# A change to a kernel

A Trainium2 kernel in raw Bass. Each change is traced through the code before it is run; then its result is given, and at the end why.

## The inputs

From the reference program:

~~~python
kernel_name = 'mk_gnn_preln_d2_gnn_r8_747c07'
~~~

The reference program's inputs, by name, type and shape:

~~~text
x: float32 [12500, 64]
src: int32 [200000]
dst: int32 [200000]
edge_attr_64: float32 [200000, 64]
L0_gnn_W_l: float32 [64, 256]
L0_gnn_b_l: float32 [256]
L0_gnn_W_r: float32 [64, 256]
L0_gnn_b_r: float32 [256]
L0_gnn_W_e: float32 [64, 256]
L0_gnn_att: float32 [4, 64]
L0_gnn_bias: float32 [64]
L0_gnn_gamma: float32 [64]
L0_gnn_beta: float32 [64]
L1_gnn_w_l: float32 [64, 64]
L1_gnn_w_r: float32 [64, 64]
L1_gnn_b: float32 [64]
~~~

## The kernel

This version passes the check below. Parts that the changes do not touch are left out, as marked.

~~~python
import numpy as np
N, E, F, H = 12500, 200000, 64, 4
NB = 98
NP = NB * 128
NT = 1563
NS = 1664
G = 128
NIT = NS // G
NHALF = NS // 16
WC = 66
MC = H * WC
AC = 329
CH = NS * 128 // 32
BIGNEG = -1.0e30
def build(nc, x, src_t, dst_t, dfirst, ea, w_l, b_l, w_r, b_r, w_e, rep, bias, v_l, v_r, cst, trow, out):
    import concourse.bass as bass
    from concourse import mybir
    f32, bf16, i32 = mybir.dt.float32, mybir.dt.bfloat16, mybir.dt.int32
    ALU, ACT, AX = mybir.AluOpType, mybir.ActivationFunctionType, mybir.AxisListType
    ds = bass.ds
    V, A, P, Q, S = nc.vector, nc.scalar, nc.tensor, nc.gpsimd, nc.sync
    def sb(name, shape, dt=f32):
        return nc.alloc_sbuf_tensor(name, shape, dt).ap()
    def dram(name, shape, dt=f32):
        return nc.dram_tensor(name, shape, dt, kind="Internal").ap()
    BIG = sb("BIG", [128, 26000 + NS * 4])
    AL = sb("AL", [128, NS * 4])
    LM = BIG[:, 26000:26000 + NS * 4]
    X0, SCR = BIG[:, 0:NB * F], BIG[:, NB * F:2 * NB * F]
    def tab(k):
        return BIG[:, 2 * NB * F + 16 + k * NS:2 * NB * F + 16 + (k + 1) * NS]
    X = AL[:, 0:NB * F]
    C = sb("C", [128, 128 + 128 + 13 + 2 + 13])
    ident, iota, sidx, padm = C[:, 0:128], C[:, 128:256], C[:, 256:269], C[:, 269:270]
    pidx, below = C[:, 270:271], C[:, 271:284]
    ring2 = BIG[:, NB * MC:NB * MC + 4096].rearrange("p (s t f) -> p s t f", t=2, f=F)
    sT1 = BIG[:, NB * MC + 4096:NB * MC + 4096 + NS + 64].bitcast(i32)
    R = sb("R", [128, 16, AC])
    Rf = R.rearrange("p s c -> p (s c)")
    Wr = Rf[:, 0:2 * MC].rearrange("p (t c) -> p t c", c=MC)
    Wz = sb("Wz", [128, MC])
    Wzs = sb("Wzs", [128, MC])
    Wb = BIG[0:1, 32070:32070 + 2 * MC].rearrange("p (t c) -> p t c", c=MC)
    a8 = sb("a8", [128, MC])
    REP = sb("REP", [128, 256 + 192])
    Wl2 = sb("Wl2", [128, 2, F])
    allone = sb("allone", [128, 128])
    ones = allone[0:1, :]
    ZR = sb("ZR", [128, 4096])
    zall = ZR[:, 0:2048].rearrange("p (s t f) -> p s t f", t=2, f=F)
    zring = ZR.rearrange("p (s t f) -> p s t f", t=2, f=F)
    zo = Rf[:, 528:1040].rearrange("p (t c) -> p t c", c=256)
    tmp = sb("tmp", [128, MC])
    oh = ZR[:, 2048:4096].rearrange("p (q s n) -> p q s n", q=4, n=128)
    mS = sb("mS", [128, 4, 16], i32)
    mR = sb("mR", [128, 4, 16])
    alq = sb("alq", [128, 2, 64])
    lmS = sb("lmS", [128, 4, 64])
    sm = sb("sm", [128, 17, NB])
    bT = sm.rearrange("p k b -> p (k b)")[0:1, 0:NS].bitcast(i32)
    sc2 = sb("sc2", [128, 3])
    rc = sb("rc", [128, NB])
    rbf_ = Rf[:, 1040:1040 + 12 * AC]
    rb = rbf_.rearrange("p (s c) -> p s c", c=AC)
    rB = rbf_[:, 0:2048].bitcast(bf16).rearrange("p (h s e) -> p h s e", h=2, e=128)
    ohT = rbf_[:, 2048:3072].rearrange("p (q s n) -> p q s n", q=2, n=128)
    hw = rbf_[:, 0:2048].rearrange("p (g h f) -> p g h f", h=4, f=F)
    PS = nc.alloc_psum_tensor("PS", [128, 8, 512], f32).ap()
    hD = dram("hD", [NP, F])
    h2D = dram("h2D", [NP, F])
    keyD = dram("keyD", [1, NS * 128 + 2])
    relF = dram("relF", [128, NS + 32])
    relD = dram("relD", [NHALF + 1, 16 * 128], bf16)
    tabD = dram("tabD", [3, NS], i32)
    zD = dram("zD", [NS // 4, 128, 8 * F])
    lmD = dram("lmD", [128, (NHALF + 2) * 64])
    class Tick:
        def __init__(self, name):
            self.s, self.n = nc.alloc_semaphore(name), 0
        def on(self, ins, k=1):
            ins.then_inc(self.s, k)
            self.n += k
            return ins
        def wait(self, *engines):
            for e in engines:
                e.wait_ge(self.s, self.n)
    class Flow:
        def __init__(self, name):
            self.s, self.n, self.eng = nc.alloc_semaphore(name), 0, None
        def take(self, eng, k=1):
            assert self.eng in (None, eng)
            self.eng = eng
            self.n += k
            eng.wait_ge(self.s, self.n)
        def close(self):
            if self.n:
                self.eng.wait_ge(self.s, self.n).then_inc(self.s, -self.n)
            self.n, self.eng = 0, None
    def take1(eng, sem):
        eng.wait_ge(sem, 1).then_inc(sem, -1)
    def close(*flows):
        for f in flows:
            f.close()
    sv, sa, sp, sg = Tick("sv"), Tick("sa"), Tick("sp"), Tick("sg")
    nsem = [0]
    def dsem():
        nsem[0] += 1
        return Tick(f"d{nsem[0]}")
    def dma(eng, o, i, t):
        t.on(eng.dma_start(o, i), 16)
    def v(ins):
        sv.on(ins)
        sv.wait(V)
    def barrier():
        nc.all_engine_barrier()
    def bc(ap, shape):
        return ap.to_broadcast(shape)
    dW, dC, dX, dT = dsem(), dsem(), dsem(), dsem()
    X03, X3 = (t.rearrange("p (b f) -> p b f", f=F) for t in (X0, X))
    dF, TR = tab(0)[0:1, 0:NT].bitcast(i32), tab(1)[0:1, 0:NT]
    dma(A, dF, dfirst, dT)
    dma(S, TR, trow, dT)
    dma(A, C, cst, dC)
    dma(A, X03, x.rearrange("(b p) f -> p b f", p=128), dX)
    def by_head(t, rows):
        return t[rows, :].rearrange("p (h c) -> p h c", c=WC)
    Wz4 = by_head(Wz, slice(0, 128))
    Wr4 = Wr.rearrange("p t (h c) -> p t h c", c=WC)
# ... lines 129 to 142 left out
    ONE = tab(5)[:, 0:225]
    sg.on(Q.memset(ONE, 1.0))
    sg.on(Q.memset(a84[:, :, 64:65], 1.0))
    sg.on(Q.memset(a84[:, :, 65:66], -1.0))
    sg.on(Q.memset(sT1[:, NS:NS + 64], 0))
    pad = sc2[0:1, 2:3]
    sg.on(Q.memset(pad, -5.0))
    dK = dsem()
    sg.wait(S)
    dma(S, keyD[:, 0:1], pad, dK)
    dma(S, keyD[:, NS * 128 + 1:NS * 128 + 2], pad, dK)
    CMP = tab(4)[:, 0:225]
    dT.wait(V)
    dC.wait(V, P, A)
    prow, fbi = tab(3)[0:1, 0:NT], tab(2)[0:1, 0:NT].bitcast(i32)
    v(V.tensor_scalar(fbi, dF, 7, None, ALU.arith_shift_right))
    v(V.tensor_tensor(prow, fbi, TR, ALU.add))
# ... lines 160 to 162 left out
    TB = PS[:, 0:4, :].rearrange("p k c -> p (k c)")
    for c in range(4):
        w = min(512, NT - 512 * c)
        sp.on(P.matmul(TB[:, 512 * c:512 * c + w], ones, prow[:, 512 * c:512 * c + w], start=True, stop=True))
    sp.wait(V)
    sg.wait(V)
    cnt, bst, b128, eoff, bcl = (sm[:, i, 0:13] for i in range(11, 16))
    for k in range(13):
        lo, hi = max(0, 128 * k - 97), min(NT, 128 * k + 128)
        sv.on(V.scalar_tensor_tensor(CMP[:, 0:hi - lo], TB[:, lo:hi], sidx[:, k:k + 1], ONE[:, 0:hi - lo],
                                     ALU.is_le, ALU.mult, accum_out=cnt[:, k:k + 1]))
        sv.wait(V)
    v(V.tensor_tensor(cnt, cnt, below, ALU.add))
    tI, tI3, slot = sb("tI", [128, 3, 13], i32), sb("tI3", [128, 13], i32), sm[:, 6, 0:13]
    v(V.tensor_copy(tI[:, 0, :], cnt))
    sv.wait(Q)
    dGs, dG, dB = dsem(), dsem(), dsem()
    sI = tab(6).bitcast(i32).rearrange("p (k e) -> p k e", e=128)
    dI = tab(7).bitcast(i32).rearrange("p (k e) -> p k e", e=128)
    for o, t, d in ((sI, src_t, dGs), (dI, dst_t, dG)):
        for k in range(13):
            d.on(Q.indirect_dma_start(o[:, k, :], None, t, bass.IndirectOffsetOnAxis(tI[:, 0, k:k + 1], 0)), 16)
    v(V.tensor_tensor(bst, sidx, cnt, ALU.subtract))
    v(V.tensor_scalar(b128, bst, 128.0, None, ALU.mult))
    v(V.tensor_scalar(bcl, bst, float(NB - 1), None, ALU.min))
    v(V.tensor_scalar(eoff, cnt, 128.0, None, ALU.mult))
    v(V.tensor_copy(tI[:, 1, :], bcl))
# ... lines 190 to 194 left out
    sv.wait(S)
    with nc.allow_non_contiguous_dma(reason="three small tables, once"):
        for r, t in enumerate((tI[:, 1, :], tI[:, 2, :], tI3)):
            dma(S, tabD[r, :].rearrange("(k p) -> p k", p=128), t, dB)
    dB.wait(S)
    halves = slice(0, NB // 2), slice(NB // 2, NB)
    def squared(to, frm):
        sv.wait(A)
        sa.on(A.activation(to, frm, ACT.Square))
        return sa.n
    def layernorm_relu(xin, hout, s3, t0, to, t):
        mean, var, rstd = sm[:, t0, :], sm[:, t0 + 1, :], sm[:, t0 + 2, :]
        to, full, there = to.rearrange("(b p) f -> p b f", p=128), [128, NB // 2, F], []
        for b in halves:
            v(V.tensor_reduce(mean[:, b], xin[:, b], AX.X, ALU.add))
            v(V.tensor_scalar(mean[:, b], mean[:, b], 1.0 / F, None, ALU.mult))
            v(V.tensor_tensor(hout[:, b], xin[:, b], bc(mean[:, b].unsqueeze(2), full), ALU.subtract))
            there.append(squared(s3[:, b], hout[:, b]))
        for k, b in enumerate(halves):
# ... lines 214 to 224 left out
            dma(S, to[:, b], hout[:, b], t)
    dX.wait(V)
    H0 = AL[:, 0:NB * F]
    H03 = H0.rearrange("p (b f) -> p b f", f=F)
    dH = dsem()
    layernorm_relu(X03, H03, SCR.rearrange("p (b f) -> p b f", f=F), 8, hD, dH)
    SF = tab(5)
    dGs.wait(A)
    sv.wait(A)
    sa.on(A.copy(SF, tab(6).bitcast(i32)))
    sa.wait(P)
    for k in range(13):
        sp.on(P.transpose(PS[:, 4 + k // 4, (k % 4) * 128:(k % 4) * 128 + 128], SF[:, k * 128:k * 128 + 128], ident))
    sp.wait(A)
    sg.wait(A)
    for q in range(4):
        w = min(512, NS - 512 * q)
        sa.on(A.copy(sT1[:, 512 * q:512 * q + w], PS[:, 4 + q, 0:w]))
    sa.wait(A, P)
    i1_rdy = Flow("i1_rdy")
    for half in range(4):
        A.copy(mS[:, half, :], sT1[:, 16 * half:16 * half + 16]).then_inc(i1_rdy.s, 1)
    dW.wait(V, P)
    sg.wait(V)
    lin = sm[:, 5, 0:4]
    prod = tmp[:, 0:256].rearrange("p (h f) -> p h f", f=F)
    attv = REP[:, 0:256].rearrange("p (h f) -> p h f", f=F)
    def extend(w4, n):
        v(V.tensor_tensor(prod[n], w4[:, :, 0:F], attv[n], ALU.mult))
        v(V.tensor_reduce(lin[n], prod[n], AX.X, ALU.add))
        v(V.tensor_scalar(w4[:, :, 64], lin[n], 0.2, None, ALU.mult))
        v(V.tensor_scalar(w4[:, :, 65], lin[n], -0.2, None, ALU.mult))
    v(V.tensor_scalar(a84[:, :, 0:F], attv, 0.8, None, ALU.mult))
    v(V.tensor_tensor(Wb4[:, 0, :, 0:F], Wb4[:, 0, :, 0:F], Wb4[:, 1, :, 0:F], ALU.add))
    extend(Wz4, slice(0, 128))
    for t in range(2):
        extend(Wr4[64 * t:64 * t + 64, t], slice(64 * t, 64 * t + 64))
    extend(Wb4[:, 0, :, :], slice(0, 1))
    v(V.tensor_copy(Wzs, Wz))
    v(V.tensor_tensor(Wzs[0:64, :], Wzs[0:64, :], Wr[0:64, 0, :], ALU.add))
    v(V.tensor_scalar(Wl2, Wl2, 0.25, None, ALU.mult))
    sv.wait(P)
    sp.on(P.matmul(PS[:, 4, 0:MC], ones, Wb[:, 0, :], start=True, stop=True))
    sp.wait(V)
    v(V.tensor_copy(tmp, PS[:, 4, 0:MC]))
    dG.wait(V)
    DFf, RELf, V1, V2, MR = tab(1), tab(2), tab(3), tab(4), tab(6)
    RB = tab(0)[:, 0:NS // 2].bitcast(bf16)
    REL, DF = (t.rearrange("p (k e) -> p k e", e=128) for t in (RELf, DFf))
    v(V.tensor_copy(DFf, tab(7).bitcast(i32)))
    for k in range(13):
        sv.on(V.tensor_scalar(REL[:, k, :], DF[:, k, :], b128[:, k:k + 1], None, ALU.subtract))
    sv.wait(V, P)
    for k in range(13):
        sp.on(P.transpose(PS[:, k // 4, (k % 4) * 128:(k % 4) * 128 + 128], RELf[:, k * 128:k * 128 + 128], ident))
    v(V.tensor_copy(RB, RELf))
    sv.wait(S)
    dM, dRD = dsem(), dsem()
    dma(S, relD[0:NHALF].rearrange("(k a) (b e) -> (a b) k e", a=8, e=128), RB.rearrange("p (k e) -> p k e", e=128), dRD)
    dma(S, relD[NHALF:NHALF + 1].rearrange("a (b e) -> (a b) e", e=128), RB[0:16, 0:128], dRD)
    v(V.tensor_scalar(V1, RELf, 0.0, None, ALU.is_ge))
    v(V.scalar_tensor_tensor(V2, RELf, 127.0, V1, ALU.is_le, ALU.mult))
    v(V.scalar_tensor_tensor(V1, DFf, 1.0, V2, ALU.add, ALU.mult))
    v(V.tensor_scalar(V2, V1, -1.0, None, ALU.add))
    sv.wait(S)
    dma(S, keyD[:, 1:1 + NS * 128].rearrange("o (k p e) -> (o p) k e", p=128, e=128),
        V2.rearrange("p (k e) -> p k e", e=128), dK)
    sp.wait(V)
    sa.wait(V)
    for q in range(4):
        w = min(512, NS - 512 * q)
        sv.on(V.tensor_copy(MR[:, 512 * q:512 * q + w], PS[:, q, 0:w]))
    sv.wait(S, P)
    dma(S, bT, tabD[0:1, :], dB)
    dma(S, relF[:, 0:NS], MR, dM)
    dma(S, relF[:, NS:NS + 32], MR[:, 0:32], dM)
    z4 = zo.rearrange("p t (u c) -> p (t u) c", c=128)
    at = {}
    for p in range(NB // 2 + 1):
        if p < NB // 2:
            if p >= 2:
                P.wait_ge(sa.s, at["copy", p - 2])
            sp.on(P.transpose(PS[:, p % 2, 0:128], H0[:, 128 * p:128 * p + 128], ident))
            if p >= 4:
                A.wait_ge(sp.s, at["mul", 2 * p - 7])
            sp.wait(A)
            sa.on(A.copy(z4[:, p % 4, :], PS[:, p % 2, 0:128]))
            at["copy", p] = sa.n
        if p >= 1:
            p -= 1
            P.wait_ge(sa.s, at["copy", p])
            for b in (2 * p, 2 * p + 1):
                if b >= 6:
                    P.wait_ge(sv.s, at["out", b - 6])
                if b == NB // 2 - 3:
                    dM.wait(V)
                    dK.wait(V)
                    dRD.wait(V)
                m = PS[:, 2 + b % 6, 0:MC]
                sp.on(P.matmul(m, z4[:, p % 4, :], Wr[:, b % 2, :], start=True, stop=True))
                at["mul", b] = sp.n
                sp.wait(V)
                sv.on(V.tensor_tensor(BIG[:, b * MC:(b + 1) * MC], m, tmp, ALU.add))
                at["out", b] = sv.n
    dB.wait(S, V, P)
    dH.wait(Q)
    def sems(name, n):
        return [nc.alloc_semaphore(f"{name}{i}") for i in range(n)]
    def flows(name, n):
        return [Flow(f"{name}{i}") for i in range(n)]
    hs = sems("hs", 16)
    assert [q.num for q in hs] == list(range(hs[0].num, hs[0].num + 16))
    es, st, mr, mb, mf = flows("es", 16), flows("st", 16), flows("mr", 4), flows("mb", 2), flows("mf", 2)
    gf, t_rdy, zo_rdy, oh_rdy, m_rdy, free1, wt_rdy, go, fin = flows("p1_", 9)
    for k in (0, 8):
        Q.inc_swdge_sem(hs[k:k + 8], [64] * 8, mode="add")
    for q in st:
        S.sem_inc(q.s, 16)
    S.sem_inc(mf[1].s, 1)
    S.sem_inc(free1.s, 3)
    def zslot(j):
        return zring[:, j, :, :] if j < 32 else ring2[:, j - 32, :, :]
    def zquad(q):
        return zring[:, 4 * q:4 * q + 4, :, :] if q < 8 else ring2[:, 4 * q - 32:4 * q - 28, :, :]
    def load_rel_turned(row, p):
        S.dma_start(rB[:, p, :, :].rearrange("p s e -> p (s e)"),
                    relD[row, :].rearrange("a c -> (a c)").partition_broadcast(128)).then_inc(mb[p].s, 16)
    TAKE1 = [2, 1, 0] + [1] * 29
    def scores_of(p):
        return PS[:, 2 + 2 * (p % 3):4 + 2 * (p % 3), 0:MC]
    class Table:
        made = {}
        def __init__(self, eng, tab, i, name, top, span=G, some=16):
            self.eng, self.tab, self.i, self.top, self.span, self.some = eng, tab, i, top, span, some
            if name not in self.made:
                self.made[name] = [eng.alloc_register(f"{name}{j}") for j in range(16)]
            self.regs = self.made[name]
        def __call__(self, j):
            if j % self.some == 0:
                r = j % 16
                self.eng.load(self.regs[r:r + self.some], self.tab[0:1, ds(self.i * self.span + j, self.some)])
            return self.eng.snap(self.regs[j % 16], min_val=0, max_val=self.top)
    def ahead(eng, ap):
        eng.lower_ap(ap)
        return ap
    def load_rel(row, slot):
        S.dma_start(mR[:, slot, :], relF[:, ds(row, 16)]).then_inc(mr[slot].s, 16)
    iota_ps = PS[:, 7, 384:512]
    def onehots(q):
        k = q % 4
        return V.tensor_tensor(oh[:, q % 4, :, :], bc(iota_ps.unsqueeze(1), [128, 4, 128]),
                               bc(mR[:, (q // 4) % 4, 4 * k:4 * k + 4].unsqueeze(2), [128, 4, 128]), ALU.is_equal)
    def onehots_turned(q):
        p = (q // 4) % 2
        if q % 4 == 0:
            mb[p].take(V, 16)
        k = q % 4
        return V.tensor_scalar(ohT[:, q % 2, :, :], rB[:, p, 4 * k:4 * k + 4, :], pidx, None, ALU.is_equal)
    dRD.wait(S)
    load_rel_turned(ds(0, 1), 0)
    for q in range(2):
        onehots_turned(q).then_inc(oh_rdy.s, 1)
    close(mb[0])
    def load_edges():
        with S.Fori(0, NS // 64) as i:
            et = Table(S, tabD[1:2, :], i, "e", NT * 128 - 128, 64)
            for j in range(64):
                half = j // 16
                if j % 16 == 8:
                    mf[(half + 1) % 2].take(S)
                    load_rel_turned(ds(i * 4 + half + 1, 1), (half + 1) % 2)
                if j % 4 == 0:
                    st[j // 4].take(S, 16)
                    S.sem_inc(gf.s, 1)
                S.dma_start(zslot(j)[:, 1, :], ea[ds(et(j), 128), :]).then_inc(es[j // 4].s, 16)
            close(*st, *mf)
    def gather_sources():
        with Q.Fori(0, NS // 64):
            for j in range(64):
                q = j // 4
                if j % 16 == 0:
                    i1_rdy.take(Q)
                    Q.inc_swdge_sem(hs[q:q + 4], [64] * 4, mode="sub")
                    Q.sem_inc(go.s, 1)
                if j % 4 == 0:
                    gf.take(Q)
                Q.indirect_dma_start(zslot(j)[:, 0, :], None, hD,
                                     bass.IndirectOffsetOnAxis(mS[:, j // 16, j % 16:j % 16 + 1], 0)
                                     ).then_inc(hs[q], 16)
            close(i1_rdy, gf)
    def score_products():
        with P.Fori(0, NS // 64) as i:
            pt = Table(P, bT, i, "pb", NB - 1, 64)
            def turn(p):
                for j in (2 * p, 2 * p + 1):
                    if j % 16 == 0:
                        take1(P, go.s)
                    if j % 4 == 0:
                        P.wait_ge(hs[j // 4], 64)
                        es[j // 4].take(P, 64)
                    ins = P.transpose(PS[:, p % 2, (j % 2) * 128:(j % 2) * 128 + 128],
                                      zslot(j).rearrange("p t f -> p (t f)"), ident)
                ins.then_inc(t_rdy.s, 1)
            def products(p):
                if TAKE1[p]:
                    free1.take(P, TAKE1[p])
                zo_rdy.take(P)
                for j in (2 * p, 2 * p + 1):
                    xr = ahead(P, BIG[:, ds(pt(j) * MC, MC)])
                    if j % 4 == 0:
                        oh_rdy.take(P)
                    m = scores_of(p)[:, j % 2, :]
                    P.matmul(m, zo[:, p % 2, (j % 2) * 128:(j % 2) * 128 + 128], Wz, start=True, stop=False)
                    ins = P.matmul(m, ohT[:, (j // 4) % 2, j % 4, :], xr, start=False, stop=True)
                ins.then_inc(m_rdy.s, 1)
            turn(0)
            for p in range(32):
                if p + 1 < 32:
                    turn(p + 1)
                products(p)
            close(*es, oh_rdy, free1, zo_rdy)
    def keep_turned():
        with A.Fori(0, NS // 64) as i:
            for p in range(32):
                t_rdy.take(A)
                A.copy(zo[:, p % 2, :], PS[:, p % 2, 0:256]).then_inc(zo_rdy.s, 1)
                if p % 8 == 7:
                    A.copy(mS[:, p // 8, :], sT1[:, ds(i * 64 + 64 + 2 * p - 14, 16)]).then_inc(i1_rdy.s, 1)
                if p % 2 == 1:
                    q = p // 2
                    A.dma_start(zD[ds(i * 16 + q, 1), :, :].rearrange("a p c -> (a p) c"),
                                zquad(q).rearrange("p s t f -> p (s t f)")).then_inc(st[q].s, 16)
            close(t_rdy)
    def scores():
        def weighted(p):
            m = scores_of(p)
            return V.scalar_tensor_tensor(m, m, 0.0, bc(a8.unsqueeze(1), [128, 2, MC]), ALU.max, ALU.mult)
        def summed(p):
            return V.tensor_reduce(alq[:, (p // 8) % 2, 8 * (p % 8):8 * (p % 8) + 8].rearrange("p (s h) -> p s h", h=H),
                                   scores_of(p).rearrange("p s (h c) -> p s h c", c=WC), AX.X, ALU.add)
        with V.Fori(0, NS // 64) as i:
            for p in range(32):
                m_rdy.take(V)
                weighted(p).then_inc(wt_rdy.s, 1)
                if p % 2 == 1:
                    onehots_turned(p // 2 + 2).then_inc(oh_rdy.s, 1)
                if p % 8 == 6:
                    V.sem_inc(mf[(p // 8) % 2].s, 1)
                if p % 8 == 5 and p > 8:
                    V.tensor_copy(AL[:, ds(i * 256 + 64 * (p // 8 - 1), 64)], alq[:, (p // 8 - 1) % 2, :])
                if p > 0:
                    wt_rdy.take(V)
                    summed(p - 1).then_inc(free1.s, 1)
            wt_rdy.take(V)
            summed(31).then_inc(free1.s, 1)
            V.drain().then_inc(fin.s, 1)
            fin.take(V)
            V.tensor_copy(AL[:, ds(i * 256 + 192, 64)], alq[:, 1, :])
            close(*mb, m_rdy, wt_rdy, fin)
    dM.wait(S)
    dK.wait(S)
    load_edges()
    gather_sources()
    score_products()
    keep_turned()
    scores()
    barrier()
    for q in st:
        S.wait_ge(q.s, 16)
    stored = nc.alloc_semaphore("stored")
    S.sem_inc(stored, 1)
    D, dD = BIG[:, 25998:25998 + CH + 2], dsem()
    kf = keyD[0, :]
    for h in range(4):
        dma(S, D[h:128:4, :], bass.AP(kf.tensor, 0, [[CH, 32], [1, CH + 2]]), dD)
    Fl, AT = BIG[:, 6660:6660 + CH + 1], BIG[:, 13320:13320 + CH]
    AL4 = AL.rearrange("p (j c h) -> p c j h", c=52, h=4)
    CP = BIG[:, 0:CH]
    v(V.tensor_copy(CP.rearrange("p (c j h) -> p c j h", j=32, h=4), AL4))
    sv.wait(P)
    def move(q, o, i):
        if q % 2:
            sa.on(A.copy(o, i))
        else:
            sv.on(V.tensor_copy(o, i))
    marks = []
    for q in range(13):
# ... lines 512 to 515 left out
        for r in range(4):
            sp.on(P.transpose(PS[:, q % 4, r * 128:r * 128 + 128], CP[:, (4 * q + r) * 128:(4 * q + r) * 128 + 128], ident))
        sp.wait(A if q % 2 else V)
        move(q, AT[:, q * 512:q * 512 + 512], PS[:, q % 4, :])
        marks.append((sv.n, sa.n))
# ... lines 521 to 525 left out
    B = D[:, 0:CH]
# ... lines 527 to 529 left out
    def segmented_max(out, data, flags, backwards):
        def d(ap):
            return ap[:, ::-1] if backwards else ap
        last = out[:, 0:1] if backwards else out[:, CH - 1:CH]
        keep = sc2[:, 1:3]
        v(V.tensor_copy(keep[:, 1:2], flags[:, 0:1]))
        v(V.tensor_reduce(keep[:, 1:2], flags, AX.X, ALU.min))
        v(V.tensor_tensor_scan(d(out), d(flags), d(data), BIGNEG, ALU.add, ALU.max))
        v(V.tensor_copy(keep[:, 0:1], last))
        sv.wait(P)
        for c in range(2):
            sp.on(P.matmul(PS[0:1, 4, c * 128:c * 128 + 128], keep[:, c:c + 1], ident, start=True, stop=True))
        sp.wait(V)
        v(V.tensor_copy(row[0:1, 0:256], PS[0:1, 4, 0:256]))
        v(V.memset(cR, BIGNEG))
        e3, f3, c3 = (t.rearrange("p (j h) -> p h j", h=4) for t in (eR, fR, cR))
        for h in range(4):
            if backwards:
                o, a, b = c3[:, h, 0:31][:, ::-1], f3[:, h, 1:32][:, ::-1], e3[:, h, 1:32][:, ::-1]
            else:
                o, a, b = c3[:, h, 1:32], f3[:, h, 0:31], e3[:, h, 0:31]
            v(V.tensor_tensor_scan(o, a, b, BIGNEG, ALU.add, ALU.max))
        sv.wait(P)
        sp.on(P.matmul(PS[:, 5, 0:1], cR, ones[0:1, 0:1], start=True, stop=True))
        sp.wait(V)
        v(V.tensor_copy(ini, PS[:, 5, 0:1]))
        v(V.tensor_tensor_scan(d(out), d(flags), d(data), ini, ALU.add, ALU.max))
    FWD = AL
    segmented_max(FWD, AT, Fl[:, 0:CH], False)
    segmented_max(B, FWD, Fl[:, 1:CH + 1], True)
    v(V.tensor_tensor(AT, AT, B, ALU.subtract))
    sv.wait(A)
    sa.on(A.activation(AT, AT, ACT.Exp))
    ex_rdy = sa.n
    v(V.scalar_tensor_tensor(FWD, Fl[:, 1:CH + 1], 0.0, B, ALU.is_lt, ALU.mult))
    sv.wait(P, Q)
    sg.on(Q.memset(BIG[:, 0:13320], 0.0))
    sg.on(Q.memset(BIG[:, 20000:26000], 0.0))
    sg.on(Q.memset(R[:, :, 264:265], 1.0))
    marks = []
    dL = dsem()
    LM4 = LM.rearrange("p (j c h) -> p c j h", c=52, h=4)
    for q in range(26):
        frm, to = (FWD, LM4) if q < 13 else (AT, AL4)
        k = q % 13
        if q == 13:
            P.wait_ge(sa.s, ex_rdy)
            sv.wait(S)
            sa.wait(S)
            dma(S, lmD[:, 0:NHALF * 64], LM, dL)
            dma(S, lmD[:, NHALF * 64:(NHALF + 2) * 64], LM[:, 0:128], dL)
        if q >= 4:
            sv_n, sa_n = marks[q - 4]
            P.wait_ge(sv.s, sv_n)
            P.wait_ge(sa.s, sa_n)
        for r in range(4):
            c = 4 * k + r
            sp.on(P.transpose(PS[:, q % 4, r * 128:r * 128 + 128], frm[:, c * 128:c * 128 + 128], ident))
        sp.wait(A if q % 2 else V)
        move(q, to[:, 4 * k:4 * k + 4, :, :], PS[:, q % 4, :].rearrange("p (c j h) -> p c j h", c=4, h=4))
        marks.append((sv.n, sa.n))
# ... lines 591 to 593 left out
    hb = zall.rearrange("p (q s) t f -> p q s t f", s=4)
    hq, ml = flows("hq", 4), flows("ml", 4)
    o2_rdy, hx, hz, x_rdy, px_rdy, ag_rdy, rbf, hbf, c2_acc, lm_st, mrf = flows("p2_", 11)
    def load_maxima(at, slot):
        S.dma_start(lmS[:, slot, :], lmD[:, ds(at, 64)]).then_inc(ml[slot].s, 16)
    S.sem_inc(mrf.s, 2)
    S.sem_inc(hbf.s, 4)
# ... lines 601 to 607 left out
    load_maxima(64, 1)
    sg.on(Q.memset(BIG[:, 26000:29100], 0.0))
    v(V.tensor_copy(iota_ps, iota))
    v(V.memset(BIG[:, 13320:20000], 0.0))
    v(V.memset(BIG[:, 29100:32300], 0.0))
    sg.wait(V)
    L2 = NS // 2
    def rows2(q):
        return R[:, 4 * (q % 4):4 * (q % 4) + 4, :]
    def onehot2(s):
        return V.tensor_tensor(oh[:, (s // 4) % 4, s % 4, :], iota_ps,
                               bc(mR[:, (s // 16) % 4, s % 16:s % 16 + 1], [128, 128]), ALU.is_equal)
    mr[0].take(V, 16)
    for s in range(12):
        k = onehot2(s)
    k.then_inc(o2_rdy.s, 5)
    close(mr[0])
    def load_quads():
        with S.Fori(0, NS // L2) as i:
            for q in range(L2 // 4):
                half, k = q // 4, q % 4
                if k == 1:
                    mrf.take(S)
                    load_rel((i * (L2 // 16) + half + 2) * 16, (half + 2) % 4)
                    load_maxima((i * (L2 // 16) + half + 2) * 64, (half + 2) % 4)
                hbf.take(S)
                S.dma_start(hb[:, k, :, :, :].rearrange("p s t f -> p (s t f)"),
                            zD[ds(i * (L2 // 4) + q, 1), :, :].rearrange("a p c -> (a p) c")).then_inc(hq[k].s, 16)
            close(mrf, hbf)
    def last_head():
        with A.Fori(0, NS // L2) as i:
            for q in range(L2 // 4):
                k = q % 4
                alq4 = ahead(A, AL[:, ds(i * (4 * L2) + 16 * q, 16)].rearrange("p (s h) -> p s h", h=4))
                rbf.take(A)
                r = rows2(q)
# ... lines 644 to 653 left out
                ins.then_inc(x_rdy.s, 1)
            close(rbf, lm_st, *hq, *ml)
    def first_heads():
        with Q.Fori(0, NS // L2):
            for q in range(L2 // 4):
                hx.take(Q)
                hz.take(Q)
                r = rows2(q)
                Q.tensor_tensor(r[:, :, 0:192].rearrange("p s (h f) -> p s h f", f=F),
                                bc(hb[:, q % 4, :, 0, :].unsqueeze(2), [128, 4, 3, F]),
                                bc(r[:, :, 256:259].unsqueeze(3), [128, 4, 3, F]), ALU.mult).then_inc(px_rdy.s, 1)
            close(hx, hz)
    def sums2():
        with P.Fori(0, NS // L2):
            for j in range(L2):
                if j % 4 == 0:
                    x_rdy.take(P)
                    px_rdy.take(P)
                    P.sem_inc(hbf.s, 1)
                o2_rdy.take(P)
                P.matmul(PS[:, j % 7, 0:AC], oh[:, (j // 4) % 4, j % 4, :], rows2(j // 4)[:, j % 4, :],
                         start=True, stop=True).then_inc(ag_rdy.s, 1)
            close(x_rdy, px_rdy, o2_rdy)
    def adds2():
        with V.Fori(0, NS // L2) as i:
            vt = Table(V, bT, i, "wb", NB - 1, L2, 4)
            for j in range(L2):
                a, s = ahead(V, BIG[:, ds(vt(j) * AC, AC)]), j + 12
                ag_rdy.take(V)
                if j % 4 == 3:
# ... lines 684 to 686 left out
                if s % 16 == 0:
                    mr[(s // 16) % 4].take(V, 16)
                onehot2(s % L2).then_inc(o2_rdy.s, 1)
                if j % 16 == 15:
                    V.sem_inc(mrf.s, 1)
            close(ag_rdy, c2_acc, *mr)
    load_quads()
    last_head()
    first_heads()
    sums2()
    adds2()
    for half in range(2):
        S.wait_ge(ml[half].s, 16)
    V.wait_ge(mr[1].s, 16)
    barrier()
    ACC = BIG[:, 0:NB * AC].rearrange("p (b c) -> p b c", c=AC)
    es3 = ACC[:, :, 265:329]
    den, Mx, ct = ACC[:, :, 256:260], ACC[:, :, 260:264], ACC[:, :, 264]
    SM = sm
    ac1 = SM[:, 1, :]
    def sm4(k):
        return SM[:, k:k + 4, :].rearrange("p k b -> p (k b)").rearrange("p (b h) -> p b h", h=4)
    as4, w4 = sm4(2), sm4(6)
    v(V.tensor_scalar(rc, ct, 1.0, None, ALU.max))
    v(V.reciprocal(rc, rc))
    v(V.tensor_scalar(ac1, ct, 1.0, -1.0, ALU.min, ALU.add))
    v(V.tensor_scalar(ac1, ac1, -BIGNEG, None, ALU.mult))
    v(V.tensor_tensor(Mx, Mx, bc(ac1.unsqueeze(2), [128, NB, 4]), ALU.add))
    GB = 7
    NG = NB // GB
    zg = AL[:, 0:2 * GB * 128].rearrange("p (t g c) -> p t g c", t=2, c=128)
    hDv = hD.rearrange("(b p) f -> p b f", p=128)
    dZ = [dsem(), dsem()]
    at = {}
    def self_loop_inputs(g):
        t, bs = g % 2, slice(g * GB, (g + 1) * GB)
        if g >= 2:
            S.wait_ge(sp.s, at["turn", (g - 1) * GB - 1])
            V.wait_ge(sp.s, at["turn", (g - 1) * GB - 1])
        dma(S, zg[:, t, :, 0:F], hDv[:, bs, :], dZ[t])
        sv.on(V.tensor_tensor(zg[:, t, :, F:128], es3[:, bs, :], bc(rc[:, bs].unsqueeze(2), [128, GB, F]), ALU.mult))
        at["in", g] = sv.n, dZ[t].n
    Wbd, w5 = AL[0:5 * GB, 2000:2000 + GB * F], AL[:, 2500:2500 + 5 * NB]
    w53 = w5.rearrange("p (b c) -> p b c", c=5)
    dWb = dsem()
    sg.on(Q.memset(Wbd, 0.0))
    sg.wait(Q)
    for u in range(GB):
        dma(Q, Wbd[5 * u:5 * u + 4, u * F:(u + 1) * F], b_l.rearrange("(h f) -> h f", f=F), dWb)
        dma(Q, Wbd[5 * u + 4:5 * u + 5, u * F:(u + 1) * F], bias.rearrange("(o f) -> o f", o=1), dWb)
    dI2, oh_flat = dsem(), oh.rearrange("p q s n -> p (q s n)")
    sI2 = oh_flat[:, 0:NS].bitcast(i32)
    dma(Q, sI2.rearrange("p (k e) -> p k e", e=128), src_t.rearrange("(k p) e -> p k e", p=128), dI2)
    self_loop_inputs(0)
    for b in range(NB + 1):
        if b < NB:
# ... lines 743 to 748 left out
            if b >= 2:
                P.wait_ge(sa.s, at["copy", b - 2])
            sp.on(P.transpose(PS[:, b % 2, 0:128], zg[:, g % 2, u, :], ident))
            at["turn", b] = sp.n
            if b >= 4:
# ... lines 754 to 757 left out
        if b >= 1:
            b -= 1
            m = PS[:, 2 + b % 6, 0:MC]
            if b >= 6:
                P.wait_ge(sv.s, at["sum", b - 6])
            P.wait_ge(sa.s, at["copy", b])
            sp.on(P.matmul(m, z4[:, b % 4, :], Wzs, start=True, stop=True))
            at["mul", b] = sp.n
            sp.wait(V)
# ... lines 767 to 774 left out
    v(V.tensor_tensor(w4, Mx, as4, ALU.max))
    v(V.tensor_tensor(Mx, Mx, w4, ALU.subtract))
    v(V.tensor_tensor(as4, as4, w4, ALU.subtract))
    sv.wait(A)
    sa.on(A.activation(Mx, Mx, ACT.Exp))
# ... lines 780 to 791 left out
    ow = Mx
    Y, YC, SQ, H2, AG = (BIG[:, k * NB * F:(k + 1) * NB * F] for k in range(5))
    Y3, YC3, SQ3, H23, AG3 = (t.rearrange("p (b f) -> p b f", f=F) for t in (Y, YC, SQ, H2, AG))
    sv.wait(P, Q, S)
    at = {}
    def own_inputs(g):
        t = g % 2
        if g >= 2:
            S.wait_ge(sg.s, at["own", (g - 1) * GB - 1])
        dma(S, zg[:, t, :, 0:F], hDv[:, g * GB:(g + 1) * GB, :], dZ[t])
        at["in", g] = dZ[t].n
# ... lines 803 to 805 left out
    for b in range(NB + 3):
        if b < NB:
            g, u = b // GB, b % GB
            if u == 0:
# ... lines 810 to 812 left out
                if g >= 2:
                    P.wait_ge(sa.s, at["copy5", g - 2])
                sp.on(P.transpose(PS[0:5 * GB, 2 + g % 2, 0:128], w5[:, 5 * GB * g:5 * GB * (g + 1)], ident))
                if g >= 2:
                    A.wait_ge(sp.s, at["mul", (g - 1) * GB - 1])
# ... lines 818 to 834 left out
            P.wait_ge(sv.s, at["agg", b])
            P.transpose(PS[:, k, 0:128], ACC[:, b, 0:128], ident)
            sp.on(P.transpose(PS[:, k, 128:256], ACC[:, b, 128:256], ident))
            at["turn", b] = sp.n
            if b >= 4:
# ... lines 840 to 843 left out
        if 1 <= b <= NB:
# ... lines 845 to 848 left out
            if u == 0:
                if g >= 4:
                    P.wait_ge(sv.s, at["out", g - 4])
                P.wait_ge(sa.s, at["copy5", g])
                P.matmul(yg, a5[:, g % 2, :], Wbd, start=True, stop=False)
            P.wait_ge(sa.s, at["copy", c])
            P.matmul(y, aT[:, k, 0:128], Wl2[:, 0, :], start=False, stop=False)
            sp.on(P.matmul(y, aT[:, k, 128:256], Wl2[:, 1, :], start=False, stop=u == GB - 1))
            at["mul", c] = sp.n
        if b >= 3 and (b - 3) % GB == GB - 1:
            g = (b - 3) // GB
            V.wait_ge(sp.s, at["mul", b - 3])
# ... lines 861 to 869 left out
    for k in (0, 8):
        Q.inc_swdge_sem(g1[k:k + 8], [64] * 8, mode="add")
    gf, o3_rdy, a3_rdy, c3_acc, go3, i3f, i3_rdy, r3f, r3_rdy = flows("p3_", 9)
    S.sem_inc(gf.s, 7)
    S.sem_inc(c3_acc.s, 1)
# ... lines 875 to 885 left out
    def total(t3, to, scale, there=(0, 0)):
        for k, b in enumerate(halves):
            V.wait_ge(sa.s, there[k])
            v(V.tensor_reduce(part[:, k], t3[:, b].rearrange("p b f -> p f b"), AX.X, ALU.add))
            sv.wait(P)
            sp.on(P.matmul(PS[:, 0, 0:F], allone, part[:, k], start=k == 0, stop=k == 1))
        sp.wait(V)
        v(V.tensor_scalar(to, PS[:, 0, 0:F], scale, None, ALU.mult))
    def whole(ap, n=NB):
        return bc(ap.unsqueeze(1), [128, n, F])
# ... lines 896 to 934 left out
    layernorm_relu(X3, H23, SQ3, 8, h2D, dH2)
    dB.wait(V)
    sg.wait(V)
    dH2.wait(Q)
    sv.wait(Q)
    sa.wait(A)
    for half in range(4):
        A.copy(mS[:, half, :], sT[:, 16 * half:16 * half + 16]).then_inc(i3_rdy.s, 1)
        A.copy(mR[:, half, :], rel3[:, 16 * half:16 * half + 16]).then_inc(r3_rdy.s, 1)
    at = {}
    sv.wait(P)
# ... lines 946 to 968 left out
    def tables3():
        with A.Fori(0, NS // 64 - 1) as i:
            for half in range(4):
                i3f.take(A)
                A.copy(mS[:, half, :], sT[:, ds(i * 64 + 64 + 16 * half, 16)]).then_inc(i3_rdy.s, 1)
                r3f.take(A)
                A.copy(mR[:, half, :], rel3[:, ds(i * 64 + 64 + 16 * half, 16)]).then_inc(r3_rdy.s, 1)
            close(i3f, r3f)
        r3f.take(A)
        A.copy(mR[:, 0, :], rel3[:, 0:16]).then_inc(r3_rdy.s, 1)
    def gathers3():
        def some(n):
            for j in range(n):
                q = j // 4
                if j % 16 == 0:
                    m = min(4, n // 4 - q)
                    Q.inc_swdge_sem(g1[q % 16:q % 16 + m], [64] * m, mode="sub")
                    Q.sem_inc(go3.s, 1)
                    i3_rdy.take(Q)
                if j % 4 == 0:
                    gf.take(Q)
                Q.indirect_dma_start(BIG[:, j * F:j * F + F], None, h2D,
                                     bass.IndirectOffsetOnAxis(mS[:, (j // 16) % 4, j % 16:j % 16 + 1], 0)
                                     ).then_inc(g1[q % 16], 16)
            close(i3_rdy, gf)
# ... lines 994 to 997 left out
    def bank3(q):
        return PS[:, q % 4, 0:4 * F].rearrange("p (s f) -> p s f", f=F)
# ... lines 1000 to 1071 left out
def kernel(**inputs):
# ... lines 1073 to 1078 left out
    arrays = {
# ... lines 1080 to 1086 left out
        "rep": np.tile(np.concatenate([a["L0_gnn_att"].reshape(-1), a["L0_gnn_gamma"], a["L0_gnn_beta"],
# ... lines 1088 to 1092 left out
    arrays["cst"] = np.concatenate([np.eye(128), np.tile(p[None, :], (128, 1)), p[:, None] + 128 * np.arange(13)[None, :],
                                    (p < N - (NB - 1) * 128)[:, None], p[:, None],
                                    np.tile(np.maximum(0, 128 * np.arange(13) - 97)[None, :] - 1, (128, 1))], axis=1).astype(np.float32)
# ... lines 1096 to 1098 left out
    aps = [nc.dram_tensor(k, t.shape, mybir.dt.from_np(t.dtype), kind="ExternalInput").ap() for k, t in arrays.items()]
    out = nc.dram_tensor("out", (NP, F), mybir.dt.float32, kind="ExternalOutput").ap()
# ... lines 1101 to 1104 left out
~~~

## The check

Each version is built for the chip and then run in the instruction-level simulator with its race detector on. The run must end, and the outputs must be finite and agree with the reference within bounds. A version can fail by a data race, a semaphore race, a deadlock, NaN or inf, wrong values, a read of memory that it has not written, or a refusal by the build. The simulator fills memory that was never written with NaN and refuses most reads of bytes that still belong to an earlier tile.

## Change 1, to the kernel above

~~~diff
--- before.py
+++ after.py
@@ -12,6 +12,7 @@
 AC = 329
 CH = NS * 128 // 32
 BIGNEG = -1.0e30
+MID = 44
 def build(nc, x, src_t, dst_t, dfirst, ea, w_l, b_l, w_r, b_r, w_e, rep, bias, v_l, v_r, cst, trow, out):
     import concourse.bass as bass
     from concourse import mybir
@@ -33,8 +34,7 @@
     C = sb("C", [128, 128 + 128 + 13 + 2 + 13])
     ident, iota, sidx, padm = C[:, 0:128], C[:, 128:256], C[:, 256:269], C[:, 269:270]
     pidx, below = C[:, 270:271], C[:, 271:284]
-    ring2 = BIG[:, NB * MC:NB * MC + 4096].rearrange("p (s t f) -> p s t f", t=2, f=F)
-    sT1 = BIG[:, NB * MC + 4096:NB * MC + 4096 + NS + 64].bitcast(i32)
+    sT1 = BIG[:, NB * MC:NB * MC + NS + 64].bitcast(i32)
     R = sb("R", [128, 16, AC])
     Rf = R.rearrange("p s c -> p (s c)")
     Wr = Rf[:, 0:2 * MC].rearrange("p (t c) -> p t c", c=MC)
@@ -267,37 +267,40 @@
     sp.on(P.matmul(PS[:, 4, 0:MC], ones, Wb[:, 0, :], start=True, stop=True))
     sp.wait(V)
     v(V.tensor_copy(tmp, PS[:, 4, 0:MC]))
-    dG.wait(V)
-    DFf, RELf, V1, V2, MR = tab(1), tab(2), tab(3), tab(4), tab(6)
-    RB = tab(0)[:, 0:NS // 2].bitcast(bf16)
-    REL, DF = (t.rearrange("p (k e) -> p k e", e=128) for t in (RELf, DFf))
-    v(V.tensor_copy(DFf, tab(7).bitcast(i32)))
-    for k in range(13):
-        sv.on(V.tensor_scalar(REL[:, k, :], DF[:, k, :], b128[:, k:k + 1], None, ALU.subtract))
-    sv.wait(V, P)
-    for k in range(13):
-        sp.on(P.transpose(PS[:, k // 4, (k % 4) * 128:(k % 4) * 128 + 128], RELf[:, k * 128:k * 128 + 128], ident))
-    v(V.tensor_copy(RB, RELf))
-    sv.wait(S)
-    dM, dRD = dsem(), dsem()
-    dma(S, relD[0:NHALF].rearrange("(k a) (b e) -> (a b) k e", a=8, e=128), RB.rearrange("p (k e) -> p k e", e=128), dRD)
-    dma(S, relD[NHALF:NHALF + 1].rearrange("a (b e) -> (a b) e", e=128), RB[0:16, 0:128], dRD)
-    v(V.tensor_scalar(V1, RELf, 0.0, None, ALU.is_ge))
-    v(V.scalar_tensor_tensor(V2, RELf, 127.0, V1, ALU.is_le, ALU.mult))
-    v(V.scalar_tensor_tensor(V1, DFf, 1.0, V2, ALU.add, ALU.mult))
-    v(V.tensor_scalar(V2, V1, -1.0, None, ALU.add))
-    sv.wait(S)
-    dma(S, keyD[:, 1:1 + NS * 128].rearrange("o (k p e) -> (o p) k e", p=128, e=128),
-        V2.rearrange("p (k e) -> p k e", e=128), dK)
-    sp.wait(V)
-    sa.wait(V)
-    for q in range(4):
-        w = min(512, NS - 512 * q)
-        sv.on(V.tensor_copy(MR[:, 512 * q:512 * q + w], PS[:, q, 0:w]))
-    sv.wait(S, P)
-    dma(S, bT, tabD[0:1, :], dB)
-    dma(S, relF[:, 0:NS], MR, dM)
-    dma(S, relF[:, NS:NS + 32], MR[:, 0:32], dM)
+    sv.wait(P)
+    def relative_destinations():
+        DFf, RELf, V1, V2, MR = tab(1), tab(2), tab(3), tab(4), tab(6)
+        RB = tab(0)[:, 0:NS // 2].bitcast(bf16)
+        REL, DF = (t.rearrange("p (k e) -> p k e", e=128) for t in (RELf, DFf))
+        dG.wait(A)
+        sa.on(A.copy(DFf, tab(7).bitcast(i32)))
+        sa.wait(V)
+        for k in range(13):
+            sv.on(V.tensor_scalar(REL[:, k, :], DF[:, k, :], b128[:, k:k + 1], None, ALU.subtract))
+        sv.wait(V, P, A)
+        for k in range(13):
+            sp.on(P.transpose(PS[:, 2 + k // 4, (k % 4) * 128:(k % 4) * 128 + 128], RELf[:, k * 128:k * 128 + 128], ident))
+        sa.on(A.copy(RB, RELf))
+        sa.wait(S)
+        dM, dRD = dsem(), dsem()
+        dma(S, relD[0:NHALF].rearrange("(k a) (b e) -> (a b) k e", a=8, e=128), RB.rearrange("p (k e) -> p k e", e=128), dRD)
+        dma(S, relD[NHALF:NHALF + 1].rearrange("a (b e) -> (a b) e", e=128), RB[0:16, 0:128], dRD)
+        v(V.tensor_scalar(V1, RELf, 0.0, None, ALU.is_ge))
+        v(V.scalar_tensor_tensor(V2, RELf, 127.0, V1, ALU.is_le, ALU.mult))
+        v(V.scalar_tensor_tensor(V1, DFf, 1.0, V2, ALU.add, ALU.mult))
+        v(V.tensor_scalar(V2, V1, -1.0, None, ALU.add))
+        sv.wait(S)
+        dma(S, keyD[:, 1:1 + NS * 128].rearrange("o (k p e) -> (o p) k e", p=128, e=128),
+            V2.rearrange("p (k e) -> p k e", e=128), dK)
+        sp.wait(A)
+        for q in range(4):
+            w = min(512, NS - 512 * q)
+            sa.on(A.copy(MR[:, 512 * q:512 * q + w], PS[:, 2 + q, 0:w]))
+        sa.wait(S, P)
+        dma(S, bT, tabD[0:1, :], dB)
+        dma(S, relF[:, 0:NS], MR, dM)
+        dma(S, relF[:, NS:NS + 32], MR[:, 0:32], dM)
+        return dM, dRD
     z4 = zo.rearrange("p t (u c) -> p (t u) c", c=128)
     at = {}
     for p in range(NB // 2 + 1):
@@ -316,7 +319,9 @@
             for b in (2 * p, 2 * p + 1):
                 if b >= 6:
                     P.wait_ge(sv.s, at["out", b - 6])
-                if b == NB // 2 - 3:
+                if b == MID:
+                    dM, dRD = relative_destinations()
+                if b == MID + 2:
                     dM.wait(V)
                     dK.wait(V)
                     dRD.wait(V)
@@ -334,7 +339,7 @@
         return [Flow(f"{name}{i}") for i in range(n)]
     hs = sems("hs", 16)
     assert [q.num for q in hs] == list(range(hs[0].num, hs[0].num + 16))
-    es, st, mr, mb, mf = flows("es", 16), flows("st", 16), flows("mr", 4), flows("mb", 2), flows("mf", 2)
+    es, st, mr, mb, mf = flows("es", 8), flows("st", 8), flows("mr", 4), flows("mb", 2), flows("mf", 2)
     gf, t_rdy, zo_rdy, oh_rdy, m_rdy, free1, wt_rdy, go, fin = flows("p1_", 9)
     for k in (0, 8):
         Q.inc_swdge_sem(hs[k:k + 8], [64] * 8, mode="add")
@@ -342,10 +347,6 @@
         S.sem_inc(q.s, 16)
     S.sem_inc(mf[1].s, 1)
     S.sem_inc(free1.s, 3)
-    def zslot(j):
-        return zring[:, j, :, :] if j < 32 else ring2[:, j - 32, :, :]
-    def zquad(q):
-        return zring[:, 4 * q:4 * q + 4, :, :] if q < 8 else ring2[:, 4 * q - 32:4 * q - 28, :, :]
     def load_rel_turned(row, p):
         S.dma_start(rB[:, p, :, :].rearrange("p s e -> p (s e)"),
                     relD[row, :].rearrange("a c -> (a c)").partition_broadcast(128)).then_inc(mb[p].s, 16)
@@ -394,24 +395,31 @@
                     mf[(half + 1) % 2].take(S)
                     load_rel_turned(ds(i * 4 + half + 1, 1), (half + 1) % 2)
                 if j % 4 == 0:
-                    st[j // 4].take(S, 16)
+                    st[(j // 4) % 8].take(S, 16)
                     S.sem_inc(gf.s, 1)
-                S.dma_start(zslot(j)[:, 1, :], ea[ds(et(j), 128), :]).then_inc(es[j // 4].s, 16)
+                S.dma_start(zring[:, j % 32, 1, :], ea[ds(et(j), 128), :]).then_inc(es[(j // 4) % 8].s, 16)
             close(*st, *mf)
     def gather_sources():
-        with Q.Fori(0, NS // 64):
-            for j in range(64):
-                q = j // 4
+        def some(lo, hi, wait_free):
+            for j in range(lo, hi):
+                q, half = (j // 4) % 16, (j // 16) % 4
                 if j % 16 == 0:
                     i1_rdy.take(Q)
                     Q.inc_swdge_sem(hs[q:q + 4], [64] * 4, mode="sub")
                     Q.sem_inc(go.s, 1)
-                if j % 4 == 0:
+                if j % 4 == 0 and wait_free:
                     gf.take(Q)
-                Q.indirect_dma_start(zslot(j)[:, 0, :], None, hD,
-                                     bass.IndirectOffsetOnAxis(mS[:, j // 16, j % 16:j % 16 + 1], 0)
+                Q.indirect_dma_start(zring[:, j % 32, 0, :], None, hD,
+                                     bass.IndirectOffsetOnAxis(mS[:, half, j % 16:j % 16 + 1], 0)
                                      ).then_inc(hs[q], 16)
+        some(0, 32, False)
+        gf.take(Q, 8)
+        close(i1_rdy, gf)
+        with Q.Fori(0, NS // 64 - 1):
+            some(32, 96, True)
             close(i1_rdy, gf)
+        some(96, 128, True)
+        close(i1_rdy, gf)
     def score_products():
         with P.Fori(0, NS // 64) as i:
             pt = Table(P, bT, i, "pb", NB - 1, 64)
@@ -421,9 +429,9 @@
                         take1(P, go.s)
                     if j % 4 == 0:
                         P.wait_ge(hs[j // 4], 64)
-                        es[j // 4].take(P, 64)
+                        es[(j // 4) % 8].take(P, 64)
                     ins = P.transpose(PS[:, p % 2, (j % 2) * 128:(j % 2) * 128 + 128],
-                                      zslot(j).rearrange("p t f -> p (t f)"), ident)
+                                      zring[:, j % 32, :, :].rearrange("p t f -> p (t f)"), ident)
                 ins.then_inc(t_rdy.s, 1)
             def products(p):
                 if TAKE1[p]:
@@ -453,7 +461,8 @@
                 if p % 2 == 1:
                     q = p // 2
                     A.dma_start(zD[ds(i * 16 + q, 1), :, :].rearrange("a p c -> (a p) c"),
-                                zquad(q).rearrange("p s t f -> p (s t f)")).then_inc(st[q].s, 16)
+                                zring[:, 4 * (q % 8):4 * (q % 8) + 4, :, :].rearrange("p s t f -> p (s t f)")
+                                ).then_inc(st[q % 8].s, 16)
             close(t_rdy)
     def scores():
         def weighted(p):
~~~

### Trace

1. The diff, in order.
 - `MID = 44` is added.
 - `ring2` goes; `sT1` moves from BIG column 29968 to 25872.
 - The relative-destination block becomes a function called at `b == MID`. Three copies move to A, and its PSUM banks move from 0..3 to 2..5. `sv.wait(P)` now precedes the loop.
 - V's wait on `dM`, `dK`, `dRD` is at `MID + 2`.
 - `es` and `st` shrink from 16 to 8 each; `zslot` and `zquad` go.
 - `load_edges` uses `zring[j % 32]`, `st[(j//4)%8]`, `es[(j//4)%8]`.
 - `gather_sources` is peeled: 32, then 25 trips of 64, then 32.
 - `score_products` and `keep_turned` index the 32-slot ring.

2. Does the new `sT1` overlap live data? It spans 25872 to 25872+1728 = 27600. `tab(7)` ends at 12560 + 8*1664 = 25872, and the table's block 97 ends at 98*264 = 25872. `Wb` starts at 32070. The last read is at 25*64+64+48, 16 wide, ending at 1728. It touches neighbours exactly and overlaps none of them.

3. Does the late block read tables already overwritten? V's writes up to b=45 end at 46*264 = 12144. Block 46 ends at 12408; block 47 (12408..12672) is the first to touch `tab(0)` at 12560. The wait on `dM`, `dK`, `dRD` is at b = 46, the same value as the old `NB // 2 - 3`. `dM` follows A's MR copies, which follow P's transposes. `dRD` follows A's RB copy, and `dK` follows V2. Every reader is therefore done, and `tab(7)` is read before `sa.wait(V)`.

4. What waits left with the removed block ahead of the loop? `sa.wait(V)` and a `sp.wait(V)`. V's first write to BIG[0:264] follows `sp.wait(V)` for mul 0. That mul follows `P.wait_ge(sa.s, at["copy", 0])`, so A's earlier work on `SCR` is finished. P reads `Wr` and `H0` after the new `sv.wait(P)` and the earlier `sa.wait(A, P)`. Bank 4, read into `tmp`, is drained by the same `sv.wait(P)`.

5. Banks at b = 44. Matmuls 38..43 occupy banks 4,5,6,7,2,3. Inside the function `sv.wait(V, P, A)` covers out 43, so banks 2..5 are free when the 13 transposes start (k//4 = 0..3, banks 2..5). Transposes of the main loop stay in banks 0 and 1. A reads 2..5 after `sp.wait(A)`. Mul 44 writes bank 4 after `sa.wait(S, P)`. No bank conflict remains.

6. A as writer. DFf = `tab(1)` was TR, last read by V. A is already past a `sp.wait(A)` in the loop, whose P work followed `sv.wait(P)`, so those reads precede it. `dG.wait(A)` covers the gathered `tab(7)`. RB = `tab(0)` and MR = `tab(6)` were last read by V and A before that point. The `sv.wait(V, P, A)` covers RELf before A reads it. ScalarE reading PSUM, and writing bf16 to SBUF, is legal; the Trainium skill's PSUM page limits narrow writes only into PSUM. Node numbers are below 12544, exact in fp32. The three V-to-A moves keep their values.

7. bT overwrites `sm` row space. V's b128 reads are covered by `sv.wait(S)` before the keyD DMA, and V touches no `sm` afterwards in the loop. `dB.wait(S, V, P)` still follows. `dM, dRD` are returned to the outer scope before b = 46.

8. Could the block deadlock at b=44? A has issued copy 23, needing transposes 23 and mul 39, both earlier. P needs V's out 43, which needs mul 43. A, V, P and S then chain forwards only.

9. `st` with 8 semaphores. First trip: quad 0 takes 16 (credit), quad 8 takes 32, which needs store 0. Close subtracts 32. Next trip quad 0 takes 16, given by store 8. Two stores on one semaphore never overlap, since quad 8 is loaded only after store 0 arrived; the DMA page's warning on shared semaphores is met. At the end each holds 16 from quads 8..15 of the last trip, matching `S.wait_ge(q.s, 16)`.

10. `es`: quad 0 gives 64, quad 8 gives 64 more; P takes 64, then 128. Quad 8 loads begin only after store 0, which A issues after `t_rdy` of p = 1, so P has passed the 64 wait. Close subtracts 128; a next-trip load may already have added 64, which remains for the next take.

11. Gather counts: 32 + 25*64 + 32 = 1664 = NS. `gf`: 8 + 25*16 + 8 = 416 = 26*16 increments. The ninth increment belongs to quad 8, so slot 0 is regathered only after its store. `i1_rdy`: 104 takes against 4 + 104 increments. In the body, j = 32,48,64,80 give hs 8,12,0,4 and mS halves 2,3,0,1, which match P's `hs[j // 4]`. Each `sub` of hs follows `i1_rdy.take`. Past the initial four, this take implies that P had consumed that half.

12. Are unguarded gathers 0..31 safe? They write ZR slots never used earlier in the printed lines, and `dH.wait(Q)` covers hD. mS comes from A through `i1_rdy`.

13. Does the smaller ring stall? S at j=40 needs `mf[1]` from V at p=14; V needs turn(15), quad 7, already loadable. At j=56 it needs p=22, hence turn(23), quad 11, already issued. At next-trip j=8 it needs p=30, hence quad 15. V's `mb` at p=21 needs the row issued at j=40; that request precedes quad 10. Nothing closes a cycle.

14. After phase 1 the last stores now read ZR columns 2048..4096, which `oh` reuses. Does V write `oh` too early? The first `onehot2` follows `mr[0].take(V, 16)`, whose DMA S issues in `load_rel` after all `st` waits. `hb` is loaded by S itself. The call is in unprinted lines, as are the places of `row`, `cR` and the readers of `stored`.

15. Weighing: the riskiest new access is the ring reuse of `zring` by gathers and by phase 2's `oh`. The first is closed by `gf` behind `st`, the second by `mr[0].take`. The banks 2..5 are closed by `sv.wait(V, P, A)` and `sa.wait(S, P)`. No printed line yields a fault, so a pass is forecast, with residual doubt over unprinted aliases.

Verdict before the run: it passes the check (chance of passing: 83 in 100).

### Result

The version passed the check.

## Why change 1 passed

A near version failed with a data race:

~~~text
PsumBankConflict: PSUM bank conflict (core 0): PE WRITE(PS) and the earlier DVE READ(PS) both use PSUM bank 4, partitions 0-31, and nothing orders them: the earlier instruction is DVE instruction #64 and engine PE is only synchronized with DVE instructions through #63.
Prior Instruction I-349 : DVE TensorCopy wait:S[sp]>=18 out=[dt.float32@tmp_set:[[264, 128], [1, 264]]] in=[dt.float32@PS_set+2048:[[4096, 128], [1, 264]]]  update:S[sv]++1
[cut]
~~~

From that version to this one:

~~~diff
--- before.py
+++ after.py
@@ -268,4 +268,5 @@
     sp.wait(V)
     v(V.tensor_copy(tmp, PS[:, 4, 0:MC]))
+    sv.wait(P)
     def relative_destinations():
         DFf, RELf, V1, V2, MR = tab(1), tab(2), tab(3), tab(4), tab(6)
~~~

The easiest place to break is PSUM bank 4, just before the main loop. `v(V.tensor_copy(tmp, PS[:, 4, 0:MC]))` reads it, and `v` makes only V wait. In the passing kernel before the change, the removed block's `sv.wait(V, P)` and `sv.wait(S, P)` held P back before the loop. Moving that block to `b == MID` removes both from this point. The added `sv.wait(P)` replaces them.

The near version lacks that line. Its message names DVE #64, a TensorCopy into `tmp` waiting for `S[sp]>=18`. The printed P work gives 4 + 13 + 1 = 18, so this is the same copy. PE was synchronized only through #63.

The message is cut before the PE instruction. It is likely the matmul of `b = 2`, whose bank is 2 + 2 = 4. Before it P waits only on `sa` values that do not cover the copy, because P's first loop wait on `sv` comes at `b >= 6`.

The rule comes from the message and the Trainium skill's PSUM page: two engines on one bank and quadrant need an ordering. By that page such a collision is an error on the chip too; not run.

The block's later use of banks 2 to 5 is ordered by `sv.wait(V, P, A)` before its transposes and `sa.wait(S, P)` before mul 44.

The trace in hindsight. The forecast was right. Step 4 decided it: it says bank 4 "is drained by the same `sv.wait(P)`", which is the line the near version lacks. Its list of lost waits is false: "`sa.wait(V)` and a `sp.wait(V)`". The removed block also held `sv.wait(V, P)` and `sv.wait(S, P)`, the two that kept P behind the `tmp` copy. Step 15 ranks the ring reuse above this bank.

Recounted and sound: block 47 is the first to reach column 12560, `gf` is 8 + 25*16 + 8 = 416, and `i1_rdy` has 104 takes against 108 increments.

Step 14 rested partly on left-out lines, namely the phase 2 loads, the places of `row` and `cR`, and the readers of `stored`. The pass settles these for the simulator only.

To carry over. When a block is moved later on in a kernel, list every engine named in its waits and check the last PSUM reader before its old place against the next PE write to that bank.
